# A change to a kernel

A Trainium2 kernel in raw Bass. Each change is traced through the code before it is run; then its result is given, and at the end why.

## The inputs

From the reference program:

~~~python
kernel_name = 'mk_perceiver_d2_seqx_r2_9aad09'
~~~

The reference program's inputs, by name, type and shape:

~~~text
x: float32 [16, 64, 512]
ctx_512: float32 [16, 1601, 256]
L0_xattn_Wq: float32 [512, 512]
L0_xattn_bq: float32 [512]
L0_xattn_Wk: float32 [256, 512]
L0_xattn_bk: float32 [512]
L0_xattn_Wv: float32 [256, 512]
L0_xattn_bv: float32 [512]
L0_xattn_Wo: float32 [512, 512]
L0_xattn_bo: float32 [512]
L0_attn_W_logA: float32 [16, 1, 32]
L0_attn_b_logA: float32 [16, 1]
L0_attn_W_XBC: float32 [16, 160, 32]
L0_attn_b_XBC: float32 [16, 160]
L0_attn_W_gate: float32 [16, 32, 32]
L0_attn_b_gate: float32 [16, 32]
L0_attn_W_out: float32 [512, 512]
L0_attn_b_out: float32 [512]
L0_ffn_router_w: float32 [16, 512]
L0_ffn_router_b: float32 [16]
L0_ffn_w1: float32 [2048, 512]
L0_ffn_b1: float32 [2048]
L0_ffn_w2: float32 [512, 2048]
L0_ffn_b2: float32 [512]
L1_xattn_Wq: float32 [512, 512]
L1_xattn_bq: float32 [512]
L1_xattn_Wk: float32 [256, 512]
L1_xattn_bk: float32 [512]
L1_xattn_Wv: float32 [256, 512]
L1_xattn_bv: float32 [512]
L1_attn_Wq: float32 [512, 64]
L1_attn_Wk: float32 [512, 64]
L1_attn_Wv: float32 [512, 512]
L1_ffn_w_gate: float32 [1536, 512]
L1_ffn_w_up: float32 [1536, 512]
L1_ffn_w_down: float32 [512, 1536]
~~~

## The kernel

This version passes the check below. Parts that the changes do not touch are left out, as marked.

~~~python
from contextlib import ExitStack
import numpy as np
import concourse.bass as bass
from concourse import mybir
F32 = mybir.dt.float32
BF16 = mybir.dt.bfloat16
ALU = mybir.AluOpType
ACT = mybir.ActivationFunctionType
AX = mybir.AxisListType.X
P = 128
B, L, D = 16, 64, 512
TOK = B * L
# ... lines 13 to 15 left out
KC = CD // P
H, DH = 16, D // 16
NPAIR = H // 2
KTILES = [(n, min(P, NK - n)) for n in range(0, NK, P)]
CHUNKS = [(n, min(512, NK - n)) for n in range(0, NK, 512)]
NTG = 4
TGROUPS = [KTILES[4 * j:4 * j + 4] for j in range(NTG)]
QW = 401
QUARTERS = [(0, QW)] + [(QW + (QW - 1) * c, QW - 1) for c in range(3)]
NKP = 4 * QW
PTILES = [(n, min(P, NKP - n)) for n in range(0, NKP, P)]
PGROUPS = [PTILES[4 * j:4 * j + 4] for j in range(NTG)]
NROW = 4
ROWS = P // NROW
WKW = (2 * NROW - 1) * ROWS
# ... lines 31 to 37 left out
class Kit:
    def __init__(self, nc, d, out):
# ... lines 40 to 43 left out
        self.queries = nc.dram_tensor("q_rows", (B, P // 4, 4 * 2 * KD * L), BF16, kind="Internal").ap()
# ... lines 45 to 50 left out
    def sem(self, ctx, name):
        self.used.append(self.nc.alloc_semaphore(name=name))
# ... lines 53 to 82 left out
        before = NT if self.loaded else 0
# ... lines 84 to 131 left out
def constants(k, ident, tri, low):
    nc = k.nc
    with ExitStack() as ctx:
# ... lines 135 to 138 left out
        def _(pool):
            pool.memset(ident[:], 0.0).then_inc(s_set, 1)
            pool.memset(tri[:], 1.0).then_inc(s_set, 1)
            pool.memset(low[:], 0.0).then_inc(s_set, 1)
# ... lines 143 to 148 left out
            pool.affine_select(out=tri[:, L:P], in_=tri[:, L:P], compare_op=ALU.is_ge, fill=0.0, base=-L,
                               pattern=[[0, P - L]], channel_multiplier=1).then_inc(s_done, 1)
            pool.affine_select(out=low[:], in_=low[:], compare_op=ALU.is_ge, fill=FAR, base=0,
                               pattern=[[-1, P]], channel_multiplier=1).then_inc(s_done, 1)
            pool.wait_ge(s_done, 4)
            pool.affine_select(out=low[:, 0:L], in_=low[:, 0:L], compare_op=ALU.is_ge, fill=FAR, base=L - 1,
                               pattern=[[0, L]], channel_multiplier=-1).then_inc(s_done, 1)
            pool.wait_ge(s_done, 5)
def cross0_queries(k, ident, qT, wk, wv, bk):
    nc, d = k.nc, k.d
    with ExitStack() as ctx:
        x = k.sb(ctx, "q0_x", [P, NT, D])
        xT = k.sb(ctx, "q0_xT", [P, KD, TOK])
        wq = k.sb(ctx, "q0_wq", [P, KD, D])
        bq = k.sb(ctx, "q0_bq", [P, KD])
        qf = k.sb(ctx, "q0_qf", [P, 2, 512])
        wkf = k.sb(ctx, "q0_wkf", [P, KC, KD * WKW])
        wvf = k.sb(ctx, "q0_wvf", [P, KC, D])
        banks = [k.ps(ctx, f"q0_bank{n}", [P, 512]) for n in range(4)]
        s_x = k.sem(ctx, "q0_x_in")
        s_x2 = k.sem(ctx, "q0_x_in2")
        s_w = k.sem(ctx, "q0_w_in")
        s_wkv = k.sem(ctx, "q0_wkv_in")
        s_split = k.sem(ctx, "q0_split")
        s_q = k.sem(ctx, "q0_q_done")
        s_qf = k.sem(ctx, "q0_qf_done")
        s_hi = k.sem(ctx, "q0_hi_done")
        s_lo = k.sem(ctx, "q0_lo_done")
        norm = Norm(k, ctx, "q0", x, ident, banks[0:2], xT,
                    lambda t: (s_x, 16) if t < NT // 2 else (s_x2, 16))
        block = ctx.enter_context(nc.Block())
        xv = d["x"].rearrange("(t p) n -> p t n", p=P)
        groups = [(m, c) for m in range(KD) for c in range(TOK // 512)]
        @block.sync
        def _(sp):
            sp.dma_start(x[:, 0:NT // 2, :], xv[:, 0:NT // 2, :]).then_inc(s_x, 16)
            sp.dma_start(x[:, NT // 2:NT, :], xv[:, NT // 2:NT, :]).then_inc(s_x2, 16)
            sp.dma_start(wq[:], d["L0_xattn_Wq"].rearrange("(j p) n -> p j n", p=P)).then_inc(s_w, 16)
            sp.dma_start(bq[:], d["L0_xattn_bq"]).then_inc(s_w, 16)
            sp.dma_start(wkf[:], d["L0_xattn_Wk"].rearrange("(j p) n -> p j n", p=P)).then_inc(s_wkv, 16)
            sp.dma_start(wvf[:], d["L0_xattn_Wv"].rearrange("(j p) n -> p j n", p=P)).then_inc(s_wkv, 16)
            sp.dma_start(bk[:], d["L0_xattn_bk"]).then_inc(s_wkv, 16)
            sp.wait_ge(s_wkv, 48)
        @block.vector
        def _(dve):
            norm.on_vector(dve)
            dve.wait_ge(s_wkv, 48)
            for w, f in ((wk, wkf), (wv, wvf)):
                dve.tensor_copy(w[:, 0], f[:]).then_inc(s_split, 1)
            dve.wait_ge(s_split, 2)
            for w, f in ((wk, wkf), (wv, wvf)):
                dve.tensor_tensor(w[:, 1], f[:], w[:, 0], ALU.subtract).then_inc(s_split, 1)
            for n, (m, c) in enumerate(groups):
                dve.wait_ge(s_q, n + 1)
                dve.tensor_scalar(qf[:, n % 2, :], banks[2 + n % 2][:], bq[:, m:m + 1], float(DH) ** -0.5,
                                  ALU.add, ALU.mult).then_inc(s_qf, 1)
                half = qT[:, 8 * c:8 * c + 8, :, m, :]
                src = qf[:, n % 2, :].rearrange("p (b q) -> p b q", q=L)
                dve.wait_ge(s_qf, n + 1)
                dve.tensor_copy(half[:, :, 0, :], src).then_inc(s_hi, 1)
                dve.wait_ge(s_hi, n + 1)
                dve.tensor_tensor(half[:, :, 1, :], src, half[:, :, 0, :], ALU.subtract).then_inc(s_lo, 1)
        @block.scalar
        def _(act):
            norm.on_scalar(nc, act)
        @block.tensor
        def _(pe):
            norm.on_tensor(pe)
            pe.wait_ge(s_w, 32)
            pe.wait_ge(norm.s_xT, NT)
            for n, (m, c) in enumerate(groups):
                if n >= 2:
                    pe.wait_ge(s_qf, n - 1)
                for j in range(KD):
                    last = pe.matmul(banks[2 + n % 2][:], wq[:, j, m * P:(m + 1) * P],
                                     xT[:, j, 512 * c:512 * c + 512], start=(j == 0), stop=(j == KD - 1))
                last.then_inc(s_q, 1)
PROJ = []
for _kind, _n in (("K", 0), ("K", 1), ("V", 0), ("K", 2), ("V", 1), ("K", 3), ("V", 2), ("V", 3)):
    if _kind == "K":
        PROJ += [("K", _n, m) for m in range(KD)]
    else:
        PROJ += [("V", (min(P * t + P, NKP) - 1) // QW, t) for t in ((0, 1, 2), (3, 4, 5), (6, 7, 8), (9, 10, 11, 12))[_n]]
NPROJ = len(PROJ)
CUTS = [0, 4, 8, 11, 15, 18, 22, 25, NPROJ]
SLICES = list(zip(CUTS[:-1], CUTS[1:]))
RING = 3
EXP_AFTER = 1
NPT = len(PTILES)
NKT = NPT * P
LAST_KEYS = max(n for n in range(NPROJ) if PROJ[n][0] == "K")
LAST_USE = [max(n for n in range(NPROJ) if (PROJ[n][1] == c if PROJ[n][0] == "K" else P * PROJ[n][2] < QW * (c + 1)))
            for c in range(4)]
# ... lines 242 to 250 stand in the diff
    return slots
# ... lines 252 to 263 stand in the diff
            g += 1
            groups += 1
def ring_number(b, n):
    return n if b == 0 else next(g for p in range(NPAIR) for e, g, _ in ring_events(b - 1, p) if e == ("proj", n))
def cross0_batches(k, ident, qT, wk, wv, bk, catT, bvT, wo):
    nc, d = k.nc, k.d
    with ExitStack() as ctx:
        stage = k.sb(ctx, "x0_stage", [P, 2, KC, QW])
        chi = k.sb(ctx, "x0_ctx_hi", [P, KC, NKP], BF16)
        clo = k.sb(ctx, "x0_ctx_lo", [P, KC, NKP], BF16)
        qp = k.sb(ctx, "x0_q_rows", [P, 2, 4, 2, KD, L], BF16)
        kT = k.sb(ctx, "x0_kT", [P, 2, 2, KD, NKP], BF16)
        v = k.sb(ctx, "x0_v", [P, 2, 2, NPT, D], BF16)
        prob = k.sb(ctx, "x0_prob", [P, 2, NKP])
        pT = k.sb(ctx, "x0_pT", [P, 2, 2, NPT, P], BF16)
        spare = k.x[:].rearrange("p t n -> p (t n)")
        ph = spare[:, 0:2 * NKT].bitcast(BF16).rearrange("p (u h n) -> p u h n", u=2, h=2)
        nmax = k.sb(ctx, "x0_negmax", [P, 2])
        rsum = k.sb(ctx, "x0_rowsum", [P, 4])
        rinv = k.sb(ctx, "x0_rowinv", [P, 4])
        o = spare[:, 2 * NKT:2 * NKT + 2 * NPAIR * DH].rearrange("p (u a d) -> p u a d", u=2, a=NPAIR)
        zero = k.sb(ctx, "x0_zero", [P, KC])
        score = k.ps(ctx, "x0_score", [P, 2048])
        scores = score[:].rearrange("p (c n) -> p c n", c=4)[:, :, 0:QW]
        ring = [k.ps(ctx, f"x0_ring{n}", [P, 512]) for n in range(RING)]
        pv = k.ps(ctx, "x0_pv", [P, 512])
        ctx_in = [k.sem(ctx, f"x0_ctx_in{n}") for n in range(2)]
        spilled = k.sem(ctx, "x0_q_spilled")
        qp_in = [k.sem(ctx, f"x0_qp_in{n}") for n in range(2)]
        set_done = k.sem(ctx, "x0_set")
        set_pad = k.sem(ctx, "x0_pad_set")
        set_ph = k.sem(ctx, "x0_prob_pad_set")
        chi_done = k.sem(ctx, "x0_chi_done")
        clo_done = k.sem(ctx, "x0_clo_done")
        ring_full = k.sem(ctx, "x0_ring_full")
        hi_done = k.sem(ctx, "x0_hi_done")
        ring_free = k.sem(ctx, "x0_ring_free")
        s_done = k.sem(ctx, "x0_scores_done")
        max_done = k.sem(ctx, "x0_max_done")
        exp_done = k.sem(ctx, "x0_exp_done")
        ph_done = k.sem(ctx, "x0_prob_high_done")
        pl_done = k.sem(ctx, "x0_prob_low_done")
        th_in = [k.sem(ctx, f"x0_turned_high_in{n}") for n in range(2)]
        tl_in = [k.sem(ctx, f"x0_turned_low_in{n}") for n in range(2)]
        pv_done = k.sem(ctx, "x0_pv_done")
        inv_done = k.sem(ctx, "x0_inv_done")
        o_done = k.sem(ctx, "x0_o_done")
        wo_in = k.sem(ctx, "x0_wo_in")
        s_cat = k.sem(ctx, "x0_cat_done")
        block = ctx.enter_context(nc.Block())
        ctxT = d["ctxT"].rearrange("b (j p) n -> p b j n", p=P)
        PAIRS = NPAIR * B
        @block.sync
        def _(sp):
            def load_chunk(b, c, ready):
                if b >= B:
                    return
                if ready is not None:
                    sp.wait_ge(clo_done, ready)
                n0, n = QUARTERS[c]
                sp.dma_start(stage[:, c % 2, :, 0:n], ctxT[:, b, :, n0:n0 + n]).then_inc(ctx_in[c % 2], 16)
            def load_queries(b, free):
                if b >= B:
                    return
                if free is not None:
                    sp.wait_ge(s_done, free)
                for r in range(4):
                    sp.dma_start(qp[32 * r:32 * r + 32, b % 2].rearrange("p a h m q -> p (a h m q)"),
                                 k.queries[b]).then_inc(qp_in[b % 2], 16)
            load_chunk(0, 0, None)
            load_chunk(0, 1, None)
            for a in range(4):
                sp.dma_start(k.queries[:, :, 512 * a:512 * a + 512].rearrange("b p n -> p b n"),
                             qT[32 * a:32 * a + 32].rearrange("p b h m q -> p b (h m q)")).then_inc(spilled, 16)
            load_chunk(0, 2, 1)
            load_chunk(0, 3, 2)
            sp.wait_ge(spilled, 64)
            load_queries(0, None)
            load_queries(1, None)
            load_chunk(1, 0, 3)
# ... lines 344 to 347 left out
            for b in range(B):
                for p in range(NPAIR):
                    g = NPAIR * b + p
                    u = g % 2
                    sp.wait_ge(ph_done, g + 1)
                    if g >= 2:
                        sp.wait_ge(pv_done, g - 1)
                    sp.dma_start(pT[:, u, 0], ph[:, u, 0], transpose=True).then_inc(th_in[u], 16)
                    sp.wait_ge(pl_done, g + 1)
                    sp.dma_start(pT[:, u, 1], ph[:, u, 1], transpose=True).then_inc(tl_in[u], 16)
                    if p == 1:
                        load_chunk(b + 2, 0, 4 * b + 7)
                    if p == 2 and b:
                        load_queries(b + 1, NPAIR * b)
# ... lines 362 to 369 left out
        def _(pool):
            pool.memset(chi[:, :, QW - 1:NKP], 0.0).then_inc(set_done, 1)
            pool.memset(clo[:, :, QW - 1:NKP], 0.0).then_inc(set_done, 1)
            pool.memset(zero[:], 0.0).then_inc(set_done, 1)
            pool.wait_ge(set_done, 3)
            def high_part(b, c, ready):
                n = QUARTERS[c][1]
                pool.wait_ge(ctx_in[c % 2], 16 * (2 * b + (c // 2 + 1)))
                pool.wait_ge(ring_full, ready)
                pool.tensor_tensor(chi[:, :, QW * c:QW * c + n], stage[:, c % 2, :, 0:n],
                                   zero[:].unsqueeze(2).broadcast_to([P, KC, n]), ALU.add).then_inc(chi_done, 1)
            def low_part(b, c):
                n = QUARTERS[c][1]
                at = slice(QW * c, QW * c + n)
                pool.wait_ge(chi_done, 4 * b + c + 1)
                pool.tensor_tensor(clo[:, :, at], stage[:, c % 2, :, 0:n], chi[:, :, at],
                                   ALU.subtract).then_inc(clo_done, 1)
            for c in range(4):
                low_part(0, c)
            pool.wait_ge(spilled, 64)
            for u in range(2):
                for h in range(2):
                    pool.memset(ph[:, u, h, NKP:NKT], 0.0).then_inc(set_ph, 1)
            for c in range(2):
                high_part(1, c, ring_number(0, LAST_USE[c]) + 1)
                low_part(1, c)
            splits = {0: [("high", 1, 2)], 1: [("low", 1, 2)], 2: [("high", 1, 3)], 3: [("low", 1, 3)],
                      5: [("high", 2, 0)], 6: [("low", 2, 0)], 7: [("high", 2, 1), ("low", 2, 1)]}
            for b in range(B):
                for p in range(NPAIR):
                    g = NPAIR * b + p
                    for part, ahead, c in splits.get(p, ()):
                        if b + ahead < B:
                            if part == "high":
                                high_part(b + ahead, c, ring_number(b + ahead - 1, LAST_USE[c]) + 1)
                            else:
                                low_part(b + ahead, c)
                    pool.wait_ge(ph_done, g + 1)
                    if g >= 2:
                        pool.wait_ge(tl_in[g % 2], 16 * (g // 2))
                    pool.tensor_tensor(ph[:, g % 2, 1, 0:NKP], prob[:, g % 2, :], ph[:, g % 2, 0, 0:NKP],
                                       ALU.subtract).then_inc(pl_done, 1)
        @block.tensor
        def _(pe):
            def wait_bank(g):
                if g >= RING:
                    pe.wait_ge(ring_free, g - RING + 1)
            def project(n, b_next, g):
                kind, c, m = PROJ[n]
                if all(PROJ[i][1] < c for i in range(n)):
                    pe.wait_ge(clo_done, 4 * b_next + c + 1)
                wait_bank(g)
                bank = ring[g % RING]
                steps = [(hl_w, src, j) for hl_w, src in ((0, chi), (1, chi), (0, clo)) for j in range(KC)]
                for i, (hl_w, src, j) in enumerate(steps):
                    if kind == "K":
                        w0 = WKW * m + ROWS * (-turned(c) % NROW)
                        n0, w = QW * c, QUARTERS[c][1]
                        out_, lhs, rhs = bank[:, 0:w], wk[:, hl_w, j, w0:w0 + P], src[:, j, n0:n0 + w]
                    else:
                        k0, kw = PTILES[m]
                        out_, lhs, rhs = bank[0:kw, :], src[:, j, k0:k0 + kw], wv[:, hl_w, j, :]
                    last = pe.matmul(out_, lhs, rhs, start=(i == 0), stop=(i == len(steps) - 1))
                last.then_inc(ring_full, 1)
            def scores_of(b, p):
                par = b % 2
                if p == 0:
                    pe.wait_ge(qp_in[par], 64 * (b // 2 + 1))
                    pe.wait_ge(ring_free, ring_number(b, LAST_KEYS) + 1)
                    if b == 0:
                        pe.wait_ge(set_pad, 3)
                if b or p:
                    pe.wait_ge(exp_done, NPAIR * b + p)
                for i, (hq, hk) in enumerate(((0, 0), (1, 0), (0, 1))):
                    for c, (n0, w) in enumerate(QUARTERS):
                        for u in range(2):
                            a = 2 * (p % 2) + u
                            rows = slice(ROWS * ((a + turned(c)) % NROW), ROWS * ((a + turned(c)) % NROW) + ROWS)
                            last = pe.matmul(score[L * u:L * u + L, 512 * c:512 * c + w],
                                             qp[rows, par, a, hq, p // 2, :],
# ... lines 450 to 471 stand in the diff
                for h in range(2):
                    last = pe.transpose(ring[g % RING][:, P * h:P * h + P],
                                        o[:, b % 2, 4 * h:4 * h + 4, :].rearrange("p a d -> p (a d)"), ident[:])
                last.then_inc(ring_full, 1)
            for n in range(NPROJ):
                project(n, 0, n)
            for b, plan in enumerate(PLANS):
                for p in range(len(plan)):
                    if b < B:
                        scores_of(b, p)
# ... lines 482 to 489 stand in the diff
        def _(act):
            def project_hi(n, par, g):
                kind, c, m = PROJ[n]
                act.wait_ge(ring_full, g + 1)
                if kind == "K":
                    n0, w = QW * c, QUARTERS[c][1]
                    nc.scalar.activation(kT[:, par, 0, m, n0:n0 + w], ring[g % RING][:, 0:w], ACT.Identity,
                                         bias=bk[:, KD * turned(c) + m:KD * turned(c) + m + 1]).then_inc(hi_done, 1)
                else:
                    kw = PTILES[m][1]
# ... lines 500 to 509 stand in the diff
                if g >= 2:
                    act.wait_ge(pl_done, g - 1)
                nc.scalar.activation(prob[:, g % 2, :].rearrange("p (c n) -> p c n", n=QW), scores, ACT.Exp,
                                     bias=nmax[:, g % 2:g % 2 + 1],
                                     accum_out=rsum[:, g % 4:g % 4 + 1]).then_inc(exp_done, 1)
            def high(g):
                act.wait_ge(exp_done, g + 1)
                if g >= 2:
                    act.wait_ge(th_in[g % 2], 16 * (g // 2))
                elif g == 0:
                    act.wait_ge(set_ph, 4)
                nc.scalar.copy(ph[:, g % 2, 0, 0:NKP], prob[:, g % 2, :]).then_inc(ph_done, 1)
            for n in range(NPROJ):
                project_hi(n, 0, n)
            for b, plan in enumerate(PLANS):
                for p in range(len(plan)):
                    pair = NPAIR * b + p
                    if 3 <= pair:
                        scaled(pair - 3)
                    todo = [exps, high] if b < B else []
                    seen = 0
                    for e, g, vector in ring_events(b, p):
                        if g is None:
                            continue
                        if seen == EXP_AFTER and todo:
                            todo.pop(0)(pair)
                        elif seen == EXP_AFTER + 2 and todo:
                            todo.pop(0)(pair)
                        seen += 1
                        if vector or e[0] == "out":
                            continue
                        act.wait_ge(hi_done, g)
                        project_hi(e[1], 1 - b % 2, g)
                    for do in todo:
                        do(pair)
        @block.vector
        def _(dve):
            def split_chunk(b, c):
                n = QUARTERS[c][1]
                dve.wait_ge(ctx_in[c % 2], 16 * (2 * b + (c // 2 + 1)))
                dve.tensor_copy(chi[:, :, QW * c:QW * c + n], stage[:, c % 2, :, 0:n]).then_inc(chi_done, 1)
            def project_hi(n, par, g):
                kind, c, m = PROJ[n]
                dve.wait_ge(ring_full, g + 1)
                if kind == "K":
                    n0, w = QW * c, QUARTERS[c][1]
                    dve.tensor_scalar(kT[:, par, 0, m, n0:n0 + w], ring[g % RING][:, 0:w],
                                      bk[:, KD * turned(c) + m:KD * turned(c) + m + 1], None, ALU.add).then_inc(hi_done, 1)
                else:
                    kw = PTILES[m][1]
                    dve.tensor_copy(v[0:kw, par, 0, m, :], ring[g % RING][0:kw, :]).then_inc(hi_done, 1)
            def project_lo(n, par, g):
                kind, c, m = PROJ[n]
                dve.wait_ge(hi_done, g + 1)
                if kind == "K":
                    n0, w = QW * c, QUARTERS[c][1]
                    dve.scalar_tensor_tensor(
                        kT[:, par, 1, m, n0:n0 + w], ring[g % RING][:, 0:w],
                        bk[:, KD * turned(c) + m:KD * turned(c) + m + 1],
                        kT[:, par, 0, m, n0:n0 + w], ALU.add, ALU.subtract).then_inc(ring_free, 1)
                else:
                    kw = PTILES[m][1]
                    dve.tensor_tensor(v[0:kw, par, 1, m, :], ring[g % RING][0:kw, :], v[0:kw, par, 0, m, :],
                                      ALU.subtract).then_inc(ring_free, 1)
            def inverse(g):
                dve.wait_ge(exp_done, g + 1)
                if g >= 4:
                    dve.wait_ge(o_done, g - 3)
                dve.reciprocal(rinv[:, g % 4:g % 4 + 1], rsum[:, g % 4:g % 4 + 1]).then_inc(inv_done, 1)
            for c in range(1, 4):
                dve.memset(score[:, 512 * c + QW - 1:512 * c + QW], FAR).then_inc(set_pad, 1)
            dve.wait_ge(set_pad, 3)
            dve.wait_ge(set_done, 3)
            split_chunk(0, 0)
            split_chunk(0, 1)
            for n in range(NPROJ):
                if n in (4, 11):
                    split_chunk(0, 2 if n == 4 else 3)
                project_lo(n, 0, n)
            for b, plan in enumerate(PLANS):
                for p in range(len(plan)):
                    pair = NPAIR * b + p
                    if b < B:
# ... lines 593 to 595 left out
                    for e, g, vector in ring_events(b, p):
                        if e[0] == "proj":
# ... lines 598 to 600 left out
                        elif e[0] == "out":
                            dve.wait_ge(ring_full, g + 1)
                            tok = slice(L * e[1], L * e[1] + L)
                            for n in range(4):
                                dve.tensor_scalar(catT[:, n // 2, n % 2, tok], ring[g % RING][:, L * n:L * n + L],
                                                  bvT[:, n:n + 1], None, ALU.add).then_inc((hi_done, s_cat, s_cat, ring_free)[n], 1)
                    if b < B:
# ... lines 608 to 646 left out
def state_space(k, ident, tri, x):
    nc, d = k.nc, k.d
    with ExitStack() as ctx:
        xT = k.sb(ctx, "m_xT", [P, KD, TOK])
        wB = k.sb(ctx, "m_wB", [P, NPAIR, 2 * NS])
        wC = k.sb(ctx, "m_wC", [P, NPAIR, 2 * NS])
# ... lines 653 to 656 left out
        bB = k.sb(ctx, "m_bB", [P, NPAIR])
        bC = k.sb(ctx, "m_bC", [P, NPAIR])
# ... lines 659 to 664 left out
        bT = k.sb(ctx, "m_bT", [P, NPAIR, TOK])
        cT = k.sb(ctx, "m_cT", [P, NPAIR, TOK])
# ... lines 667 to 710 left out
        projections = [(w, dst, pr, c) for w, dst in ((0, bT), (1, cT)) for pr in range(NPAIR) for c in range(2)]
# ... lines 712 to 743 left out
        def _(pe):
# ... lines 745 to 753 left out
            for n, (w, dst, pr, c) in enumerate(projections):
# ... lines 755 to 782 left out
            def products(n):
                t, g = units[n]
                pe.wait_ge(s_mix, n + 1)
                if n == 0:
                    pe.wait_ge(s_xn, NT)
                if n >= 2:
                    pe.wait_ge(s_yg, n - 1)
                for a in range(4):
                    last = pe.matmul(banks[6 + n % 2][32 * a:32 * a + 32, 0:P],
                                     xn[:, t, P * g + 32 * a:P * g + 32 * a + 32], mix[:, n % 2, a, :],
                                     start=True, stop=True)
                last.then_inc(s_y, 1)
            for n, (t, g) in enumerate(units):
# ... lines 796 to 805 left out
                if n >= 2:
                    products(n - 2)
# ... lines 808 to 813 left out
            products(len(units) - 2)
            products(len(units) - 1)
# ... lines 816 to 824 left out
        def _(act):
# ... lines 826 to 829 left out
            for n, (w, dst, pr, c) in enumerate(projections):
# ... lines 831 to 836 left out
            for n in range(len(units)):
# ... lines 838 to 840 left out
                nc.scalar.activation(dec[:, n % 2], banks[n % 2][:].rearrange("p (a i) -> p a i", a=4), ACT.Exp,
                                     scale=-1.0).then_inc(s_dec, 1)
        @block.vector
        def _(dve):
# ... lines 845 to 894 left out
            for n, (t, g) in enumerate(units):
# ... lines 896 to 905 left out
class Split:
# ... lines 907 to 916 left out
    def on_sync(self, sp):
        for n, (src, _, _) in enumerate(self.pieces):
# ... lines 919 to 925 left out
    def low_on_gpsimd(self, pool):
        for n, (_, hi, lo) in enumerate(self.pieces):
# ... lines 928 to 932 left out
def block_ffn(k, ident, x):
    nc, d = k.nc, k.d
    F = NB * BW
    with ExitStack() as ctx:
# ... lines 937 to 994 left out
        def _(pool):
# ... lines 996 to 1003 left out
            for n, (blk, c) in enumerate(groups):
# ... lines 1005 to 1012 left out
        def _(pe):
# ... lines 1014 to 1021 left out
            def hidden(n):
# ... lines 1023 to 1025 left out
                for i, (hw, hx) in enumerate(TERMS):
# ... lines 1027 to 1058 left out
            for t in range(NT):
                if t >= 2:
                    pe.wait_ge(s_out, t - 1)
                for i, (hh, hw) in enumerate(TERMS):
# ... lines 1063 to 1070 left out
        def _(act):
            def high(n):
# ... lines 1073 to 1081 left out
            for n, (blk, c) in enumerate(groups):
# ... lines 1083 to 1087 left out
                if n >= 1:
                    high(n - 1)
                for i in dq.turns(n - 1):
                    dq.high_on_scalar(act, i)
            high(len(groups) - 1)
# ... lines 1093 to 1096 left out
        def _(dve):
# ... lines 1098 to 1137 left out
            for n, (blk, c) in enumerate(groups):
# ... lines 1139 to 1171 left out
def cross1_queries(k, ident, x, qk, cq, cT, cT_in, cn, cn_in):
    nc, d = k.nc, k.d
    with ExitStack() as ctx:
# ... lines 1175 to 1210 left out
        def _(pe):
# ... lines 1212 to 1214 left out
            for n, (m, c) in enumerate(groups):
# ... lines 1216 to 1227 left out
            for n, (m, c) in enumerate(kgroups):
# ... lines 1229 to 1238 left out
        def _(dve):
# ... lines 1240 to 1243 left out
            for n, (m, c) in enumerate(groups):
# ... lines 1245 to 1250 left out
            for n, (m, c) in enumerate(kgroups):
# ... lines 1252 to 1254 left out
def cross1_batches(k, ident, x, qk, cq, cT, cT_in, cn, cn_in):
    nc, d = k.nc, k.d
    with ExitStack() as ctx:
# ... lines 1258 to 1260 left out
        pT = k.sb(ctx, "y_pT", [P, NTG, 512])
# ... lines 1262 to 1265 left out
        rinv = k.sb(ctx, "y_rinv", [P, 1])
        score = k.ps(ctx, "y_score", [P, 2048])
        tb = [k.ps(ctx, f"y_turn{n}", [P, 512]) for n in range(2)]
        pv = k.ps(ctx, "y_pv", [P, 512])
# ... lines 1270 to 1319 left out
        def _(pe):
            def tile(u, par, scores, products):
                if scores:
# ... lines 1323 to 1328 left out
                    if products:
                        pe.wait_ge(s_e, u)
                    for c, (n0, w) in enumerate(CHUNKS):
                        for s in range(2):
                            for j in range(KC):
                                last = pe.matmul(score[L * s:L * s + L, 512 * c:512 * c + w],
                                                 queries[:, j, L * s:L * s + L], cT[:, par, s, j, n0:n0 + w],
                                                 start=(j == 0), stop=(j == KC - 1))
                    last.then_inc(s_s, 1)
                if products:
# ... lines 1339 to 1343 left out
                    def turn(j):
# ... lines 1345 to 1347 left out
                        for i, (k0, kw) in enumerate(TGROUPS[j]):
                            last = pe.transpose(tb[t][0:kw, P * i:P * i + P], prob[:, other, k0:k0 + kw], ident[:])
                        last.then_inc(s_t, 1)
                    def product(j):
                        pe.wait_ge(s_tf, 5 * (u - 1) + j + 1)
                        for i, (k0, kw) in enumerate(TGROUPS[j]):
                            for s in range(2):
                                last = pe.matmul(pv[L * s:L * s + L, 0:CD], pT[0:kw, j, P * i + L * s:P * i + L * s + L],
                                                 cn[0:kw, other, s, 4 * j + i, :],
# ... lines 1357 to 1381 left out
        def _(act):
            def tile(u, par, scores, products):
                other = 1 - par
                def turned_back(j):
                    t = (other + j) % 2
                    n, kw = P * len(TGROUPS[j]), TGROUPS[j][0][1]
                    act.wait_ge(s_t, 5 * (u - 1) + j + 1)
                    nc.scalar.copy(pT[0:kw, j, 0:n], tb[t][0:kw, 0:n]).then_inc(s_tf, 1)
                if products:
# ... lines 1391 to 1396 left out
                if products:
# ... lines 1398 to 1403 left out
        def _(dve):
            def tile(u, par, scores, products):
# ... lines 1406 to 1416 left out
                if products:
                    other = 1 - par
                    dve.wait_ge(s_e, u)
                    dve.reciprocal(rinv[:], stat[:, other, 3:4]).then_inc(s_inv, 1)
                    dve.wait_ge(s_inv, u)
                    dve.wait_ge(s_pv, u)
                    dve.tensor_scalar(o[:], pv[:, 0:CD], rinv[:], None, ALU.mult).then_inc(s_o, 1)
# ... lines 1424 to 1431 left out
DQ = 64
def self1(k, ident, low, x, wug, wd, w_in):
    nc, d = k.nc, k.d
    with ExitStack() as ctx:
# ... lines 1436 to 1442 left out
        pT = k.sb(ctx, "s_pT", [P, NT, P])
# ... lines 1444 to 1463 left out
        def _(sp):
            for n, w in enumerate(("L1_attn_Wq", "L1_attn_Wk")):
# ... lines 1466 to 1472 left out
        def _(pe):
# ... lines 1474 to 1505 left out
            for t in range(NT):
# ... lines 1507 to 1509 left out
                pe.matmul(banks[2 + t % 4][:], pT[:, t, :], v[:, t, :], start=True, stop=True).then_inc(s_o, 1)
        @block.scalar
        def _(act):
# ... lines 1513 to 1517 left out
            for t in range(NT):
                nc.scalar.activation(prob[:, t, :], sc[:, t, :], ACT.Exp, bias=stat[:, 1, t:t + 1],
                                     scale=float(DQ) ** -0.5, accum_out=stat[:, 2, t:t + 1]).then_inc(s_e, 1)
        @block.vector
        def _(dve):
# ... lines 1523 to 1527 left out
            for t in range(NT):
                dve.tensor_tensor(sc[:, t, :], banks[6 + t // 4][:, P * (t % 4):P * (t % 4) + P], low[:],
# ... lines 1530 to 1534 left out
            for n in range(2):
                dve.wait_ge(s_t, n + 1)
                dve.tensor_copy(pT[:, 4 * n:4 * n + 4, :],
# ... lines 1538 to 1550 left out
class Dequant:
# ... lines 1552 to 1555 left out
    def __init__(self, k, ctx, stage, free, bank, ident):
        self.k, self.nc, self.bank, self.ident, self.free = k, k.nc, bank, ident, free
        self.w = stage[:].rearrange("p a n -> p (a n)").rearrange("p (s n) -> p s n", n=512)
        self.scale = k.sb(ctx, "w_scale", [P, self.SLOTS, 2, 512 // QB])
# ... lines 1560 to 1568 left out
        for n, name in enumerate(self.MATRICES):
            src = k.d[name].rearrange("(o p) c -> p o c", p=P)
            for a in range(MF):
                j, og = (a // (MF // 4), a % (MF // 4)) if n < 2 else (a, 0)
                c0 = (j * NF if n < 2 else 512 * j) + 512 * og
                self.pieces.append((src[:, 4 * og:4 * og + 4, P * j:P * j + P], k.scratch[name][:, :, c0:c0 + 512]))
# ... lines 1575 to 1599 left out
    def front_on_vector(self, dve, i):
        w = self.w[:, i % self.SLOTS, :]
        blocks = w.rearrange("p (b n) -> p b n", n=QB)
        s, inv = self.scale[:, i % self.SLOTS, 0], self.scale[:, i % self.SLOTS, 1]
# ... lines 1604 to 1618 left out
    def multiply_on_gpsimd(self, pool, i):
        blocks = self.w[:, i % self.SLOTS, :].rearrange("p (b n) -> p b n", n=QB)
        pool.wait_ge(self.s_unit, 6 * i + 6)
        pool.tensor_tensor(blocks, blocks, self.scale[:, i % self.SLOTS, 0].unsqueeze(2).broadcast_to([P, 512 // QB, QB]),
# ... lines 1623 to 1639 left out
def quant_ffn(k, ident, x, wug, wd, s_w):
    nc, d = k.nc, k.d
    with ExitStack() as ctx:
# ... lines 1643 to 1704 left out
        def _(pool):
# ... lines 1706 to 1718 left out
            for n, m in enumerate(by_gpsimd):
# ... lines 1720 to 1724 left out
        def _(pe):
            norm.on_tensor(pe)
            for n, (w, m, c) in enumerate(groups):
# ... lines 1728 to 1734 left out
                for i, (hw, hx) in enumerate(TERMS):
# ... lines 1736 to 1742 left out
            for m in range(MF):
                pe.wait_ge(s_ol, m + 1)
                for t in range(NT):
                    for i, (hh, hw) in enumerate(TERMS):
# ... lines 1747 to 1751 left out
        def _(act):
# ... lines 1753 to 1756 left out
            for t in range(NT):
                act.wait_ge(norm.s_turned, t + 1)
                nc.scalar.activation(uT[:, :, t * P:(t + 1) * P], banks[t][:].rearrange("p (j n) -> p j n", j=KD),
                                     ACT.Identity, bias=big[:], scale=unit[:, 0, 1:2]).then_inc(norm.s_xT, 1)
# ... lines 1761 to 1765 left out
            def rounded(dst, src, n, done):
                nc.scalar.activation(dst, src, ACT.Identity, bias=big[:], scale=unit[:, n, 1:2]).then_inc(done, 1)
            for n in range(half):
                hidden(n)
            def chain(c):
# ... lines 1771 to 1780 left out
                if 2 <= c <= MF + 1:
                    i = c - 2
                    act.wait_ge(s_sg, i + 1)
                    nc.scalar.activation(tmp[:, i % NB_T, :], tmp[:, i % NB_T, :], ACT.Identity, bias=big[:],
                                         scale=65536.0).then_inc(s_sr, 1)
# ... lines 1786 to 1792 left out
            for m in range(MF + 1):
# ... lines 1794 to 1799 left out
                if m - 1 in by_gpsimd:
                    act.wait_ge(s_h1, m)
                    nc.scalar.activation(gate[:, m - 1, :], gate[:, m - 1, :], ACT.Identity, bias=unbig[:],
                                         scale=1.0).then_inc(s_whole, 1)
# ... lines 1804 to 1911 left out
def cross0(k, ident, x):
    d = k.d
    with ExitStack() as c0:
        catT = k.sb(c0, "catT", [P, 2, 2, TOK])
        bvT = k.sb(c0, "bvT", [P, 4])
        qT = x[:].rearrange("p t n -> p (t n)").bitcast(BF16).rearrange("p (b h m q) -> p b h m q", b=B, h=2, m=KD)
# ... lines 1918 to 1925 left out
def build(nc, d, out):
    k = Kit(nc, d, out)
    with ExitStack() as ctx:
        ident = k.sb(ctx, "ident", [P, P])
        tri = k.sb(ctx, "tri", [P, P])
        low = k.sb(ctx, "low", [P, P])
        constants(k, ident, tri, low)
# ... lines 1933 to 1943 left out
        self1(k, ident, low, x, wug, wd, w_in)
# ... lines 1945 to 1957 left out
def lay_out(i):
    f = np.ascontiguousarray
    pairs = lambda a: a.reshape((2, 4, 2, DH) + a.shape[1:])
    ctx = i["ctx_512"]
    return {
# ... lines 1963 to 1971 left out
        "L0_attn_WX": f(i["L0_attn_W_XBC"][:, 0:DH].transpose(2, 0, 1)),
        "L0_attn_WB": f(i["L0_attn_W_XBC"][:, DH:DH + NS].transpose(2, 0, 1)),
        "L0_attn_WC": f(i["L0_attn_W_XBC"][:, DH + NS:].transpose(2, 0, 1)),
        "L0_attn_WG": f(i["L0_attn_W_gate"].transpose(2, 0, 1)),
        "L0_attn_WA": f(i["L0_attn_W_logA"][:, 0].T),
        "L0_attn_bX": f(i["L0_attn_b_XBC"][:, 0:DH].reshape(1, D)),
        "L0_attn_bB": columns(i["L0_attn_b_XBC"][:, DH:DH + NS]),
        "L0_attn_bC": columns(i["L0_attn_b_XBC"][:, DH + NS:]),
# ... lines 1980 to 1994 left out
def kernel(**inputs):
# ... lines 1996 to 2004 left out
    return r.results[0]["out"].reshape(B, L, D)
~~~

## The check

Each version is built for the chip and then run in the instruction-level simulator with its race detector on. The run must end, and the outputs must be finite and agree with the reference within bounds. A version can fail by a data race, a semaphore race, a deadlock, NaN or inf, wrong values, a read of memory that it has not written, or a refusal by the build. The simulator fills memory that was never written with NaN and refuses most reads of bytes that still belong to an earlier tile. The race detector takes semaphore waits and drains, with what follows from them, as order. Queue order serves between TensorE's matmuls and transposes, except in the row-tile case below; on another engine it does not order a compute instruction's write after an earlier compute instruction's read, whatever the distance. It also counts as data races, when nothing orders them, two engines on one PSUM bank and 32-partition quadrant, reads included; two matmuls from different row tiles of one tiling mode into one bank and quadrant; and two Pool instructions in which different Q7 cores both read or both write the same 16 partitions, the cores being counted from each operand's start partition. A wait on an engine's compute instruction covers its earlier compute instructions. Most reads of SBUF or PSUM bytes last written under another tensor's name are refused, padding included.

## Change 1, to the kernel above

~~~diff
--- before.py
+++ after.py
@@ -242,9 +242,12 @@
 def batch_plan(b):
     slots = []
     for p in range(NPAIR if b < B else 3):
-        steps = [("proj", n) for n in range(*SLICES[p])] if b < B - 1 else []
-        if 2 <= NPAIR * b + p < NPAIR * B + 2:
-            steps.append(("pv", NPAIR * b + p - 2))
+        due = 2 <= NPAIR * b + p < NPAIR * B + 2
+        steps = [("high", NPAIR * b + p - 2)] if due else []
+        if b < B - 1:
+            steps += [("proj", n) for n in range(*SLICES[p])]
+        if due:
+            steps.append(("low", NPAIR * b + p - 2))
         if b and p == 2:
             steps.append(("out", b - 1))
         slots.append(steps)
@@ -252,12 +255,12 @@
 PLANS = [batch_plan(b) for b in range(B + 1)]
 RING_BASE = [NPROJ]
 for _plan in PLANS:
-    RING_BASE.append(RING_BASE[-1] + sum(1 for s in _plan for e in s if e[0] != "pv"))
+    RING_BASE.append(RING_BASE[-1] + sum(1 for s in _plan for e in s if e[0] in ("proj", "out")))
 def ring_events(b, p):
-    g = RING_BASE[b] + sum(1 for s in PLANS[b][:p] for e in s if e[0] != "pv")
+    g = RING_BASE[b] + sum(1 for s in PLANS[b][:p] for e in s if e[0] in ("proj", "out"))
     groups = 0
     for e in PLANS[b][p]:
-        if e[0] == "pv":
+        if e[0] in ("high", "low"):
             yield e, None, False
         else:
             yield e, g, groups == EXP_AFTER and b < B
@@ -450,22 +453,23 @@
                                              kT[rows, par, hk, p // 2, QW * c:QW * c + w],
                                              start=(i == 0), stop=(i == 2))
                 last.then_inc(s_done, 1)
-            def products(g):
+            def products(g, hp):
                 pp, u, vpar = g % NPAIR, g % 2, g // NPAIR % 2
-                if pp == 0:
-                    pe.wait_ge(ring_free, RING_BASE[g // NPAIR])
-                if g:
-                    pe.wait_ge(o_done, g)
-                pe.wait_ge(th_in[u], 16 * (g // 2 + 1))
-                for hp in range(2):
-                    if hp:
-                        pe.wait_ge(tl_in[u], 16 * (g // 2 + 1))
-                    for t, (k0, kw) in enumerate(PTILES):
-                        for hv in range(2 - hp):
-                            last = pe.matmul(pv[:, 0:2 * DH], pT[0:kw, u, hp, t, :],
-                                             v[0:kw, vpar, hv, t, 2 * DH * pp:2 * DH * (pp + 1)],
-                                             start=(hp == 0 and t == 0 and hv == 0), stop=(hp == 1 and t == NPT - 1))
-                last.then_inc(pv_done, 1)
+                if hp == 0:
+                    if pp == 0:
+                        pe.wait_ge(ring_free, RING_BASE[g // NPAIR])
+                    if g >= 2:
+                        pe.wait_ge(o_done, g - 1)
+                    pe.wait_ge(th_in[u], 16 * (g // 2 + 1))
+                else:
+                    pe.wait_ge(tl_in[u], 16 * (g // 2 + 1))
+                for t, (k0, kw) in enumerate(PTILES):
+                    for hv in range(2 - hp):
+                        last = pe.matmul(pv[:, 2 * DH * u:2 * DH * u + 2 * DH], pT[0:kw, u, hp, t, :],
+                                         v[0:kw, vpar, hv, t, 2 * DH * pp:2 * DH * (pp + 1)],
+                                         start=(hp == 0 and t == 0 and hv == 0), stop=(hp == 1 and t == NPT - 1))
+                if hp:
+                    last.then_inc(pv_done, 1)
             def turned_out(b, g):
                 pe.wait_ge(o_done, NPAIR * (b + 1))
                 wait_bank(g)
@@ -482,8 +486,8 @@
                     for e, g, _ in ring_events(b, p):
                         if e[0] == "proj":
                             project(e[1], b + 1, g)
-                        elif e[0] == "pv":
-                            products(e[1])
+                        elif e[0] in ("high", "low"):
+                            products(e[1], int(e[0] == "low"))
                         else:
                             turned_out(e[1], g)
         @block.scalar
@@ -500,10 +504,11 @@
                     nc.scalar.copy(v[0:kw, par, 0, m, :], ring[g % RING][0:kw, :]).then_inc(hi_done, 1)
             def scaled(g):
                 pp, opar = g % NPAIR, g // NPAIR % 2
+                w0 = 2 * DH * (g % 2)
                 act.wait_ge(inv_done, g + 1)
                 act.wait_ge(pv_done, g + 1)
-                nc.scalar.activation(o[0:L, opar, pp, :], pv[0:L, 0:DH], ACT.Copy, scale=rinv[0:L, g % 4:g % 4 + 1])
-                nc.scalar.activation(o[L:P, opar, pp, :], pv[L:P, DH:2 * DH], ACT.Copy,
+                nc.scalar.activation(o[0:L, opar, pp, :], pv[0:L, w0:w0 + DH], ACT.Copy, scale=rinv[0:L, g % 4:g % 4 + 1])
+                nc.scalar.activation(o[L:P, opar, pp, :], pv[L:P, w0 + DH:w0 + 2 * DH], ACT.Copy,
                                      scale=rinv[L:P, g % 4:g % 4 + 1]).then_inc(o_done, 1)
             def exps(g):
                 act.wait_ge(max_done, g + 1)
~~~

### Trace

**Step 1. The hunks.**
- `batch_plan`: the event `("pv", g)` becomes `("high", g)` before the slot's projections and `("low", g)` after them, with g = 8b + p − 2.
- `RING_BASE`, `ring_events`: ring numbers count `proj` and `out` events; `high` and `low` yield `None`.
- `products(g, hp)`: split in two halves. The output moves to `pv[:, 64u : 64u+64]`, u = g % 2. The `o_done` wait goes from `g` to `g - 1`. `pv_done` rises after the low half.
- PE loop: dispatches `high`/`low` to `products`.
- `scaled`: reads `pv` at column `w0 = 64 * (g % 2)`.

**Step 2. Ring numbering.** Before, every event except `pv` counted, which means `proj` and `out`. The new filter counts the same events in the same order, so `RING_BASE` (28, 56, …) and `ring_number` are unchanged. ACT skips `g is None` before `seen += 1`, so `exps` and `high` keep their places. The printed DVE branches test only `"proj"` and `"out"`. The plan names `"high"`/`"low"` do not reach Pool, which uses its own `splits` table. The counts agree.

**Step 3. Shapes and banks.** DH = 32. `pv` is `[P, 512]` fp32, 2 KiB a partition: one bank. `score` has 4 banks, `ring` 3 and `pv` 1, which makes all 8, and nothing is added. Even g writes columns 0–63 (bytes 0–255), odd g columns 64–127 (bytes 256–511), both on partitions 0–127. `scaled` reads 0–31 and 32–63, or 64–95 and 96–127. All are in bounds, written by PE and read by ACT, both legal for PSUM. The two halves share one bank on all four quadrants.

**Step 4. First reads.** `scaled(1)` reads columns 64–127 after `act.wait_ge(pv_done, 2)`. The second increment comes from the last matmul of `products(1, 1)`, and `products(1, 0)` wrote those columns under the name `x0_pv` with `start=True`. No unwritten bytes are read.

**Step 5. Accumulation groups.** Do two groups overlap in the bank? PE order: slot 2 runs scores(2), high(0), projections 8–10, low(0); slot 3 runs scores(3), high(1), projections 11–14, low(1). Group g closes in its own slot before group g+1 starts. The projections between the halves write `ring` banks. The Trainium skill, "PSUM — Partial Sum Buffer", states that a first matmul clears the written-bits of its own bank, not the data, and that matmuls complete in program order. So `start` of group 1 leaves columns 0–63 intact, and low(g) adds onto high(g). `pv_done` still rises once per g, to 128. The sums stay right.

**Step 6. Same-column reuse.** high(g) overwrites the columns of g − 2. It waits `o_done >= g - 1`, and `scaled(k)` brings `o_done` to k + 1 on its second activation, so this covers `scaled(g-2)`. For g = 2 the wait is 1 (`scaled(0)`); for g = 127 it is 126 (`scaled(125)`). By address the reuse is closed by this wait.

**Step 7. Same bank, other columns.** Is high(g), writing one half, ordered against `scaled(g-1)`, reading the other half? The old `pe.wait_ge(o_done, g)` did that. The remaining waits are taken in turn for g = 1.

ACT order, with `if 3 <= pair: scaled(pair - 3)` first in each slot: … exps(1), high-copy(1) in slot 1; exps(2), high-copy(2) in slot 2; then slot 3 opens with `scaled(0)`. Its waits are `inv_done >= 1` and `pv_done >= 1`, the latter from low(0) at the end of PE slot 2.

PE slot 3:
- `scores_of(0, 3)` waits `exp_done >= 3`, which is exps(2), earlier on ACT than `scaled(0)`.
- high(1): pp = 1, so there is no `ring_free` wait; `g >= 2` is false, so there is no `o_done` wait.
- `th_in[1] >= 16` comes from the transpose of g = 1, which waited `ph_done >= 2`, the ACT copy in slot 1. `g >= 2` is false on SP too, so there is no `pv_done` wait.

None of these follows `scaled(0)`. In the other direction, `scaled(0)` waits for nothing of PE later than low(0): it stands before every `ring_full` wait of ACT slot 3, and `inverse(0)` waits `exp_done >= 1`. The lines that call `inverse` are left out. For `inverse(0)` to follow high(1), it would have to stand after a slot-3 ring wait. In the passing version that could not lie behind `products(1)`, which needed `o_done >= 1`. In the new order such a late placement could order this first pair; it is not printed and is not assumed.

So 26 PE matmuls (13 tiles × 2) write `pv[:, 64:128]` while ACT reads `pv[0:64, 0:32]` and `pv[64:128, 32:64]`, in the same bank and quadrants.

**Step 8. A middle and the last trip.** g = 50 (slot pair 52, b = 6, p = 4): scores(52) waits `exp_done >= 52` (exps(51), ACT slot 51). `o_done >= 49` is `scaled(48)`, at the start of ACT slot 51. `th_in[0] >= 416` follows `ph_done >= 51`, ACT slot 50. `scaled(49)` opens ACT slot 52 and is covered by none of them. For g = 127 (b = 16, p = 1), no scores and no projections run: high(127) waits `o_done >= 126`, and both halves run free of `scaled(126)`. Here the only ring event after high(127) is `out`, which waits `o_done >= 128`, so no DVE placement closes the gap either. The PSUM page cited above states that disjoint columns of one bank and quadrant still collide between engines, and the check counts two engines on one bank and quadrant as a data race. This is a data race on `x0_pv`.

**Step 9. Deadlock from moving high earlier?** high(g) in slot g+2 now stands before that slot's projections. It needs `th_in` of g, so `ph_done >= g+1` (ACT slot g) and `pv_done >= g-1` (PE slot g). It also needs `scaled(g-2)` (ACT slot g+1 start, after low(g−2)). All belong to earlier slots. For pp = 0, g = 8 in slot (1, 2): `ring_free >= RING_BASE[1] = 56` counts ring events up to slot (0, 7). The SP queue issues the transposes of g after chunk loads waiting on `clo_done`, which depend on projections of slots before g+2 in the printed calls; the other calls are left out. ACT's `th_in` wait in its copy for pair g needs only g − 2. No cycle shows.

**Step 10. `pT`, `v`, semaphores.** SP overwrites `pT[:, u]` after `pv_done >= g - 1`, which covers both halves of g − 2. For `v`: in slot (1, 0), high(6) reads parity 0 while projections for batch 2 write parity 0 of `kT` only (n = 0–3); slot (1, 1) holds n = 4–7, also keys. V projections start at n = 8 in slot (1, 2), after low(7). Each semaphore keeps one incrementer and its totals, so no semaphore race arises.

**Step 11. Forecast.** The build should accept the kernel, values are consistent by address, and no deadlock shows. The one fault is the missing order between the PE writes of group g and the ACT reads of `scaled(g-1)` in the single `pv` bank, caused by `o_done, g - 1`. It should be met first at g = 1 against `scaled(0)`, and it recurs on every pair. The forecast is a data race, a PSUM bank conflict.

Verdict before the run: it fails with a data race (chance of passing: 3 in 100).

### Result

The version failed with a data race.

~~~text
PsumBankConflict: PSUM bank conflict (core 0): Activation READ(x0_pv) and the earlier PE WRITE(x0_pv) both use PSUM bank 7, partitions 0-31, and nothing orders them: the earlier instruction is PE instruction #441 and engine Activation is only synchronized with PE instructions through #415.
Prior Instruction I-2319 :  PE Matmult out=[dt.float32@x0_pv_set+64:[[512, 128], [1, 64]]] in=[dt.bfloat16@x0_v_set+6720:[[26624, 128], [1, 64]], dt.bfloat16@x0_pT_set+3328:[[6656, 128], [1, 128]]] start_tensor_calc=False stop_tensor_calc=False tile_size=(128, 128) tile_position=(0, 0) 
Current Instruction I-13986 : ACT Activation wait:S[x0_pv_done]>=1 out=[dt.float32@x_set+3328:[[4096, 64], [1, 32]]] in=[dt.float32@x0_pv_set:[[512, 64], [1, 32]], 0, dt.float32@x0_rowinv_set:[[4, 64], [1, 1]], 0] func=ActivationFunctionType.Copy 
~~~

## Trying a fix

Step 7 found this. PE #441 writes `x0_pv_set+64`, the second matmul of high(1): #415 plus 24 scores plus 2. The Activation read, waiting `x0_pv_done` >= 1, is `scaled(0)`. All eight banks are taken, so high(g) must wait for `scaled(g-1)`.

~~~diff
--- before.py
+++ after.py
@@ -459,6 +459,6 @@
                     if pp == 0:
                         pe.wait_ge(ring_free, RING_BASE[g // NPAIR])
-                    if g >= 2:
-                        pe.wait_ge(o_done, g - 1)
+                    if g:
+                        pe.wait_ge(o_done, g)
                     pe.wait_ge(th_in[u], 16 * (g // 2 + 1))
                 else:
~~~

`o_done >= g` puts every high(g) after both reads of `scaled(g-1)`, and low(g) follows on PE. The split and the two column halves stay. The wait now stands before slot g+2's projections, but `scaled(g-1)` opens ACT slot g+2 and needs low(g-1) from PE slot g+1. A deadlock would need `inverse(g-1)` behind slot g+2's ring events; its calls are left out, but likely stand in slot g-1. The remaining risk is small. Chance of passing: 92 in 100.

The patched version passed the check.

The run confirms that the new wait orders `pv` on all pairs and brings no deadlock; it was not run on a chip. The patch cures the fault. It gives up the overlap of high(g) with `scaled(g-1)`, so the alternating columns stay but buy none. The early high half stays. The forecast guessed at left-out lines for `inverse`; the pass shows only that they do not deadlock. No other printed place needs mending.

## Why change 1 failed

The rule comes from the check and the Trainium skill, "PSUM — Partial Sum Buffer": two engines on one bank and 32-partition quadrant need an order, even at disjoint columns. In the starting kernel `pe.wait_ge(o_done, g)` under `if g` gave it. A chip would be harmed when the accesses overlap in time: that page reports a `PSUM_COLLISION` error and mostly wrong reads (not run on a chip).

The trace in hindsight. Step 7 decided it and named the reported pair, `products(1, 0)` against `scaled(0)`.

False steps:
- Step 2, "`RING_BASE` (28, 56, …)", and step 9, "`RING_BASE[1] = 56`": `PROJ` holds 16 key and 13 value entries, so `NPROJ` is 29 and the bases are 29 and 58.
- Step 10, "Each semaphore keeps one incrementer": `hi_done` rises on ACT and DVE, `chi_done` on DVE and Pool.

Step 7 left the left-out lines for `inverse` open, and step 9 rested in part on left-out calls. The message settles step 7's doubt about `inverse(0)`: ACT is synchronized with PE only through #415. The failing run reported the first pair alone, so it does not test the later pairs of step 8.

To carry over. When a change double-buffers a PSUM accumulator by columns and relaxes the wait to the user two trips back, check whether both halves lie in one 2 KiB bank on the same quadrants. If they do, the TensorE write and the other engine's reads of the previous trip must still be ordered, one after the other, by a wait of their own or through others.
